# A change to a kernel

A Trainium2 kernel in raw Bass. Each change is traced through the code before it is run; then its result is given, and at the end why.

## The reference

~~~python
import numpy as np
import jax
import jax.numpy as jnp
def _softmax(x, axis=-1):
    return jax.nn.softmax(x, axis=axis)
def _gelu(x):
    return jax.nn.gelu(x, approximate=True)
def _silu(x):
    return jax.nn.silu(x)
def _sigmoid(x):
    return jax.nn.sigmoid(x)
def _layernorm(x, axis=-1, eps=1e-05):
    m = jnp.mean(x, axis=axis, keepdims=True)
    v = jnp.var(x, axis=axis, keepdims=True)
    return (x - m) / jnp.sqrt(v + eps)
def _scatter_add(tgt, idx, src, axis=0):
    return tgt.at[idx].add(src)
def _segment_sum(src, seg, n):
    return jax.ops.segment_sum(src, seg, n)
kernel_name = 'mk_gnn_preln_d2_gnn_r32_5c0507'
def setup_inputs(seed: int=0):
    np.random.seed(seed)
    _w = jnp.asarray
    def _rec_inputs():
        import jax
        import jax.numpy as jnp
        _gk = jax.random.key(seed)
        x = -0.000202 + 1 * jax.random.normal(jax.random.fold_in(_gk, 1), (3125, 64), jnp.float32)
        _s = jax.random.randint(jax.random.fold_in(_gk, 2), (50000,), 0, 3125, jnp.int32)
        _d = jax.random.randint(jax.random.fold_in(_gk, 3), (50000,), 0, 3125, jnp.int32)
        _loop = jnp.arange(3125, dtype=jnp.int32)
        src = jnp.concatenate([_s, _d, _loop])
        dst = jnp.concatenate([_d, _s, _loop])
        _o = jnp.argsort(dst, stable=True)
        src = src[_o]
        dst = dst[_o]
        edge_weight1 = -0.000414295 + 0.999828 * jax.random.normal(jax.random.fold_in(_gk, 13), (103125, 1), jnp.float32)
        return (x, src, dst, edge_weight1)
    x, src, dst, edge_weight1 = _rec_inputs()
    def _L0_gnn_setup():
        import jax, jax.numpy as jnp
        import numpy as np
        N_NODES = 3125
        N_EDGES = 50000
        IN_FEAT = 64
        OUT_FEAT = 64
        key = jax.random.key(seed)
        k1, k2, k3, k4, k5 = jax.random.split(key, 5)
        x = jax.random.normal(k1, (N_NODES, IN_FEAT), dtype=jnp.float32)
        row = jax.random.randint(k2, (N_EDGES,), 0, N_NODES, dtype=jnp.int32)
        col = jax.random.randint(k3, (N_EDGES,), 0, N_NODES, dtype=jnp.int32)
        col = jnp.where(col == row, (col + 1) % N_NODES, col)
        edge_index = jnp.stack([row, col], axis=0)
        W = jax.random.normal(k4, (2, IN_FEAT, OUT_FEAT), dtype=jnp.float32) * 0.05
        b = jax.random.normal(k5, (OUT_FEAT,), dtype=jnp.float32) * 0.05
        return {'x': x, 'edge_index': edge_index, 'W': W, 'b': b}
    _L0_gnn_all = _L0_gnn_setup()
    _L0_gnn_in = {k: v for k, v in _L0_gnn_all.items() if k in ('W', 'b')}
    del _L0_gnn_all
    def _L1_gnn_setup():
        import jax, jax.numpy as jnp
        import numpy as np
        N = 3125
        E = 50000
        H = 64
        T = 2
        def gru_cell(x, h, W_ih_t, W_hh_t, b_ih_t, b_hh_t):
            gi = x @ W_ih_t.T + b_ih_t
            gh = h @ W_hh_t.T + b_hh_t
            ir, iz, inn = jnp.split(gi, 3, axis=1)
            hr, hz, hn = jnp.split(gh, 3, axis=1)
            r = jax.nn.sigmoid(ir + hr)
            z = jax.nn.sigmoid(iz + hz)
            n = jnp.tanh(inn + r * hn)
            return (1.0 - z) * n + z * h
        key = jax.random.key(seed)
        ks = jax.random.split(key, 12)
        hv = jax.random.normal(ks[0], (N, H), dtype=jnp.float32)
        he = jax.random.normal(ks[1], (E, 1), dtype=jnp.float32)
        src = jax.random.randint(ks[2], (E,), 0, N, dtype=jnp.int32)
        dst = jax.random.randint(ks[3], (E,), 0, N, dtype=jnp.int32)
        s_msg = 1.0 / np.sqrt(2 * H + 1)
        W_msg = jax.random.uniform(ks[4], (T, 2 * H, 2 * H + 1), jnp.float32, -s_msg, s_msg)
        b_msg = jax.random.uniform(ks[5], (T, 2 * H), jnp.float32, -s_msg, s_msg)
        s_gru = 1.0 / np.sqrt(H)
        W_ih = jax.random.uniform(ks[6], (T, 3 * H, 2 * H), jnp.float32, -s_gru, s_gru)
        W_hh = jax.random.uniform(ks[7], (T, 3 * H, H), jnp.float32, -s_gru, s_gru)
        b_ih = jax.random.uniform(ks[8], (T, 3 * H), jnp.float32, -s_gru, s_gru)
        b_hh = jax.random.uniform(ks[9], (T, 3 * H), jnp.float32, -s_gru, s_gru)
        return {'hv': hv, 'he': he, 'src': src, 'dst': dst, 'W_msg': W_msg, 'b_msg': b_msg, 'W_ih': W_ih, 'W_hh': W_hh, 'b_ih': b_ih, 'b_hh': b_hh}
    _L1_gnn_all = _L1_gnn_setup()
    _L1_gnn_in = {k: v for k, v in _L1_gnn_all.items() if k in ('W_msg', 'b_msg', 'W_ih', 'W_hh', 'b_ih', 'b_hh')}
    del _L1_gnn_all
    return {'x': x, 'src': src, 'dst': dst, 'edge_weight1': edge_weight1, 'L0_gnn_W': _L0_gnn_in['W'], 'L0_gnn_b': _L0_gnn_in['b'], 'L1_gnn_W_msg': _L1_gnn_in['W_msg'], 'L1_gnn_b_msg': _L1_gnn_in['b_msg'], 'L1_gnn_W_ih': _L1_gnn_in['W_ih'], 'L1_gnn_W_hh': _L1_gnn_in['W_hh'], 'L1_gnn_b_ih': _L1_gnn_in['b_ih'], 'L1_gnn_b_hh': _L1_gnn_in['b_hh']}
def reference(x, src, dst, edge_weight1, L0_gnn_W, L0_gnn_b, L1_gnn_W_msg, L1_gnn_b_msg, L1_gnn_W_ih, L1_gnn_W_hh, L1_gnn_b_ih, L1_gnn_b_hh):
    import jax
    import jax.numpy as jnp
    def _L0_gnn_ref(x, edge_index, W, b):
        import jax, jax.numpy as jnp
        import numpy as np
        N_NODES = 3125
        N_EDGES = 50000
        IN_FEAT = 64
        OUT_FEAT = 64
        row, col = (edge_index[0], edge_index[1])
        ones = jnp.ones((edge_index.shape[1],), dtype=x.dtype)
        deg = jax.ops.segment_sum(ones, row, num_segments=N_NODES)
        dis = jnp.where(deg > 0, jax.lax.rsqrt(jnp.maximum(deg, 1.0)), 0.0)
        w = -(dis[row] * dis[col])
        def prop(h):
            return jax.ops.segment_sum(w[:, None] * h[row], col, num_segments=N_NODES)
        tx0 = x
        tx1 = prop(x)
        out = tx0 @ W[0] + tx1 @ W[1] + b
        return jax.nn.relu(out)
    def _L1_gnn_ref(hv, he, src, dst, W_msg, b_msg, W_ih, W_hh, b_ih, b_hh):
        import jax, jax.numpy as jnp
        import numpy as np
        N = 3125
        E = 50000
        H = 64
        T = 2
        def gru_cell(x, h, W_ih_t, W_hh_t, b_ih_t, b_hh_t):
            gi = x @ W_ih_t.T + b_ih_t
            gh = h @ W_hh_t.T + b_hh_t
            ir, iz, inn = jnp.split(gi, 3, axis=1)
            hr, hz, hn = jnp.split(gh, 3, axis=1)
            r = jax.nn.sigmoid(ir + hr)
            z = jax.nn.sigmoid(iz + hz)
            n = jnp.tanh(inn + r * hn)
            return (1.0 - z) * n + z * h
        n_nodes = hv.shape[0]
        n_rounds = W_msg.shape[0]
        for t in range(n_rounds):
            feat = jnp.concatenate([hv[dst], hv[src], he], axis=1)
            act = feat @ W_msg[t].T + b_msg[t]
            a = jax.ops.segment_sum(act, dst, num_segments=n_nodes)
            hv = gru_cell(a, hv, W_ih[t], W_hh[t], b_ih[t], b_hh[t])
        return hv
    edge_index = jnp.stack([src, dst])
    h = jnp.maximum(_layernorm(x, axis=-1), 0.0)
    x = x + _L0_gnn_ref(h, edge_index, L0_gnn_W, L0_gnn_b)
    h = jnp.maximum(_layernorm(x, axis=-1), 0.0)
    x = x + _L1_gnn_ref(h, edge_weight1, src, dst, L1_gnn_W_msg, L1_gnn_b_msg, L1_gnn_W_ih, L1_gnn_W_hh, L1_gnn_b_ih, L1_gnn_b_hh)
    return x
_drawn_inputs = setup_inputs
def setup_inputs(seed=0):
    import zlib
    import numpy as np
    out = dict(_drawn_inputs(seed))
    spreads = {}
    factors = {'L1_gnn_b_hh': 2.81}
    for name, (base, spread) in spreads.items():
        noise = np.random.default_rng([zlib.crc32(name.encode()), seed]).standard_normal(out[name].shape)
        drawn = base * np.exp(spread * noise) if base else spread * noise
        out[name] = jnp.asarray(drawn.astype(out[name].dtype))
    for name, factor in factors.items():
        out[name] = (out[name] * factor).astype(out[name].dtype)
    return out
~~~

## The kernel

This version passes the check below. Parts that the changes do not touch are left out, as marked.

~~~python
import numpy as np
import concourse.bass as bass
import concourse.mybir as mybir
from concourse.alu_op_type import AluOpType as ALU
F32, BF16, FP16, I32 = mybir.dt.float32, mybir.dt.bfloat16, mybir.dt.float16, mybir.dt.int32
U32 = mybir.dt.uint32
ACT = mybir.ActivationFunctionType
AX = mybir.AxisListType
N, F, E = 3125, 64, 103125
P, NB = 125, 25
EROWS, EP = 125, 825
D = 13
SLOTS = 4
WCAP = 128 * SLOTS
KEYS = D * NB
KPAD = KEYS + 1
NPAIR = -(-N // (2 * D))
PAIRS = 4
TURNS = NPAIR // PAIRS
NW = 2 * NPAIR
NDIF = 5
DC = NW * D
NWT = 256
COUNT_MAX = 256
MAGIC = 1.5 * 2 ** 23
EPS = 1e-5
G, NG = 5, 5
PARTS = 3 * F
SLOT = 256
XW = F + 4
GATES = 4 * F
REC = 4
ACC = F + 2
PH_WORDS = 9010
def build_program(nc, x, src, dst, ew, w0, b0, wmsg, bmsg, wih, whh, bih, bhh, out):
    from contextlib import ExitStack
    ctx = ExitStack()
    sb = lambda name, shape, dt: ctx.enter_context(nc.sbuf_tensor(name, shape, dt))
    sem = lambda name: ctx.enter_context(nc.semaphore(name))
    recs = nc.dram_tensor("edge_records", (E * REC,), F32).ap()
    weight_sums = nc.dram_tensor("weight_sums", (3, DC * NB), F32).ap()
    feat_rows = nc.dram_tensor("feature_rows", (N, F), F32).ap()
    with ctx:
        counts = sb("counts", [128, NB, DC], BF16)
        xs = sb("xs", [P, NB, F], F32)
        state = sb("state", [P, NB, XW], F32)
        ident = sb("ident", [128, 128], F32)
        identb = sb("identb", [128, 128], BF16)
        w01 = sb("w01", [128, F], F32)
        bias0 = sb("bias0", [P, F], F32)
        wc1 = sb("wc1", [128, 2, 3 * F], F32)
        wc2 = sb("wc2", [XW, 2, GATES], F32)
        dis = sb("dis", [P, NB], F32)
        ndis = sb("ndis", [P, NB], F32)
# ... lines 55 to 58 left out
        ps = ctx.enter_context(nc.psum_tensor("ps", [128, 8, 512], F32))
# ... lines 60 to 89 left out
        acc = g_(NB * ACC, parts=P).rearrange("p (b f) -> p b f", f=ACC)
# ... lines 91 to 107 left out
        r_ = Carve(phase[:, :], PH_WORDS)
        parts = [r_((NB * (PARTS + 1) + 1) // 2, dt=BF16)[:, 0:NB * (PARTS + 1)].rearrange(
            "p (b f) -> p b f", f=PARTS + 1) for _ in range(2)]
        x1 = r_(G * 2 * F, parts=P).rearrange("p (b f) -> p b f", f=2 * F)
        x2 = r_(G * XW, parts=P).rearrange("p (b f) -> p b f", f=XW)
        wsums = phase[0:P, r_.at:r_.at + 3 * NB * NB].rearrange("p (k b c) -> p k b c", k=3, b=NB)
        assert 3 * NB * NB <= G * 2 * (P + F)
        xT = r_(G * 2 * P).rearrange("p (b c n) -> p b c n", b=G, c=2)
        rz = r_(G * 2 * F, parts=P).rearrange("p (b f) -> p b f", f=2 * F)
        nn = r_(G * 2 * F, parts=P).rearrange("p (b f) -> p b f", f=2 * F)
        ua = r_(G * F, parts=P).rearrange("p (b f) -> p b f", f=F)
        ub = r_(G * F, parts=P).rearrange("p (b f) -> p b f", f=F)
        stat = r_(4 * G, parts=P).rearrange("p (k b) -> p k b", k=4)
# ... lines 121 to 131 left out
        ps_sum = [ps[:, 3 * k:3 * k + 3, :].rearrange("p a (c f) -> p (a c) f", f=SLOT) for k in range(2)]
        ps_T, ps_G = ps[:, 6, :].rearrange("p (s n) -> p s n", s=4), ps[:, 7, 0:GATES]
# ... lines 134 to 154 left out
        counted = sem("counted")
        state_ready = sem("state_ready")
        sums_ready = sem("sums_ready")
        x1_state, x1_ready = sem("x1_state"), sem("x1_ready")
        trans_done = sem("trans_done")
        trans_out = sem("trans_out")
        gates_done = sem("gates_done")
        gates_out = sem("gates_out")
        tanh_in, tanh_out = sem("tanh_in"), sem("tanh_out")
        var_in, std_out = sem("var_in"), sem("std_out")
        result_ready, stored = sem("result_ready"), sem("stored")
# ... lines 166 to 170 left out
            def link(ins, wait=True):
                count[0] += 1
                ins.then_inc(s, 1)
                if wait:
                    eng.wait_ge(s, count[0])
                return count[0]
# ... lines 177 to 181 left out
        out_v = out.rearrange("(b p) f -> p b f", p=P)
        N_WEIGHTS = 2 + 2 * 7
        def out_count(t, k):
            if isinstance(k, int) and k < 0:
                return out_count(t - 1, k + NB)
            return k + 1 if t == 0 else NB + 2 * NB * (t - 1) + 2 * (k + 1)
        at = {}
        block = ctx.enter_context(nc.Block())
        @block.vector
        def _(v):
# ... lines 192 to 261 left out
            def write_parts(to, gb, source, a):
                hi, mid, lo = (parts[to][0:P, gb, k * F:(k + 1) * F] for k in range(3))
                link(nc.vector.tensor_copy(hi, source))
                link(tt(a, source, hi, ALU.subtract))
                link(nc.vector.tensor_copy(mid, a))
                return tt(lo, a, mid, ALU.subtract)
            def scale_by_degree(fast):
# ... lines 269 to 275 left out
                if not fast:
# ... lines 277 to 279 left out
                for g in range(NG):
                    gb = slice(g * G, (g + 1) * G)
                    link(tt(ub, state[:, gb, 0:F], bc(dis[:, gb], G), ALU.mult))
                    link(write_parts(0, gb, ub, ua))
                for k in range(2):
                    link(nc.vector.memset(parts[k][0:P, :, PARTS:], 1.0))
                at["features", fast] = link.count[0]
            def gathered_sums(k, index, width):
                link(nc.vector.memset(acc[:, :, :], 0.0))
                with v.Fori(0, EP) as r:
                    v.wait_ge(g_in, 48 * (k * EP + r + 1))
                    nc.vector.tensor_copy(g_idf, g_idx[:, index:index + 1]).then_inc(g_hot, 1)
                    v.wait_ge(g_hot, 2 * (k * EP + r) + 1)
                    ts(hot_n, iota_n, g_idf, None, ALU.is_equal).then_inc(g_hot, 1)
                    v.wait_ge(g_summed, k * EP + r + 1)
                    for b in range(4):
                        n = min(7, NB - 7 * b)
                        a = acc[:, 7 * b:7 * b + n, 0:width]
                        s = ps[0:P, b, 0:7 * ACC].rearrange("p (s f) -> p s f", f=ACC)[:, 0:n, 0:width]
                        tt(a, a, s, ALU.add).then_inc(g_added, 1)
                    v.wait_ge(g_added, 4 * (k * EP + r + 1))
            def sums_to_x1(t, g, fast):
                gb = slice(g * G, (g + 1) * G)
                v.wait_ge(x1_state, t * NG + g + 1)
                if fast:
                    v.wait_ge(sums_ready, t * NG + g + 1)
                    s = ps_sum[(t * NG + g) % 2]
                    i = red(ua if t == 0 else x1[:, :, F:], s[0:P, 0:G, 0:PARTS].rearrange("p b (k f) -> p b f k", k=3),
                            AX.X, ALU.add)
                    if t > 0:
                        i.then_inc(x1_ready, 1)
                        return
                    link(i)
                    link(nc.vector.tensor_copy(state[:, gb, F + 1:F + 2], s[0:P, 0:G, PARTS:PARTS + 1]))
                    tt(x1[:, :, F:], ua, bc(ndis[:, gb], G), ALU.mult).then_inc(x1_ready, 1)
                elif t > 0:
                    nc.vector.tensor_copy(x1[:, :, F:], acc[:, gb, 0:F]).then_inc(x1_ready, 1)
                else:
                    link(nc.vector.tensor_copy(state[:, gb, F + 1:F + 2], acc[:, gb, F:F + 1]))
                    link(nc.vector.tensor_copy(state[:, gb, F:F + 1], acc[:, gb, F + 1:F + 2]))
                    tt(x1[:, :, F:], acc[:, gb, 0:F], bc(ndis[:, gb], G), ALU.mult).then_inc(x1_ready, 1)
            def finish_first(g):
                gb = slice(g * G, (g + 1) * G)
                v.wait_ge(gates_out, out_count(0, (g + 1) * G - 1))
                bias = bias0[:, :].unsqueeze(1).broadcast_to([P, G, F])
                link(tt(ua, nn[:, :, 0:F], bias, ALU.add))
                link(stt(xs[:, gb, :], ua, 0.0, xs[:, gb, :], ALU.max, ALU.add))
                link(red(stat[:, 0, :], xs[:, gb, :], AX.X, ALU.add))
                link(ts(stat[:, 1, :], stat[:, 0, :], 1.0 / F, None, ALU.mult))
                link(tt(ua, xs[:, gb, :], bc(stat[:, 1, :], G), ALU.subtract))
                link(tt(ub, ua, ua, ALU.mult))
                link(red(stat[:, 2, :], ub, AX.X, ALU.add))
                ts(stat[:, 2, :], stat[:, 2, :], 1.0 / F, EPS, ALU.mult, ALU.add).then_inc(var_in, 1)
                v.wait_ge(std_out, g + 1)
                link(nc.vector.reciprocal(stat[:, 0, :], stat[:, 3, :]))
                return stt(state[:, gb, 0:F], ua, 0.0, bc(stat[:, 0, :], G), ALU.max, ALU.mult)
            def finish_gru(t, g):
                gb = slice(g * G, (g + 1) * G)
                v.wait_ge(gates_out, out_count(t, (g + 1) * G - 1))
                link(tt(ua, rz[:, :, 0:F], nn[:, :, F:], ALU.mult))
                tt(ua, ua, nn[:, :, 0:F], ALU.add).then_inc(tanh_in, 1)
                v.wait_ge(tanh_out, (t - 1) * NG + g + 1)
                link(tt(ua, state[:, gb, 0:F], ub, ALU.subtract))
                link(tt(ua, ua, rz[:, :, F:], ALU.mult))
                return tt(state[:, gb, 0:F], ua, ub, ALU.add)
            def rounds(t, fast):
                if t == 0 and fast:
                    v.wait_ge(wsum_in, 48)
                    link(red(state[:, :, F:F + 1], wsums.rearrange("p k b c -> p b k c"), AX.XY, ALU.add))
                for g in range(NG + 1):
                    if g < NG:
                        sums_to_x1(t, g, fast)
                    if g == 0:
                        continue
                    gb = slice((g - 1) * G, g * G)
                    i = finish_first(g - 1) if t == 0 else finish_gru(t, g - 1)
                    if t == 2:
                        link(i)
                        tt(xs[:, gb, :], state[:, gb, 0:F], xs[:, gb, :], ALU.add).then_inc(result_ready, 1)
                    elif fast:
                        link(i)
                        i = write_parts((t + 1) % 2, gb, state[:, gb, 0:F], ua)
                    else:
                        link(i)
                        i = nc.vector.tensor_copy(g_rows[:, gb, :], state[:, gb, 0:F])
                    if t < 2:
                        i.then_inc(state_ready, 1)
                        v.wait_ge(state_ready, t * NG + g)
# ... lines 368 to 402 left out
        def _(g):
# ... lines 404 to 428 left out
            def x1_state_half(t, n):
                gb = slice(n * G, (n + 1) * G)
                if t > 0:
                    g.wait_ge(state_ready, (t - 1) * NG + n + 1)
                if t + n > 0:
                    g.wait_ge(trans_done, G * (t * NG + n))
                if t == 0:
                    gp.tensor_copy(x1[:, :, 0:F], state[:, gb, 0:F]).then_inc(x1_state, 1)
                else:
                    link(gp.tensor_copy(x2, state[:, gb, :]))
                    gp.tensor_tensor(x1[:, :, 0:F], state[:, gb, 0:F],
                                     state[:, gb, F + 1:F + 2].broadcast_to([P, G, F]), ALU.mult).then_inc(x1_state, 1)
# ... lines 441 to 482 left out
        def _(a):
# ... lines 484 to 488 left out
            def rounds(fast):
                a.wait_ge(dve, at["degree", fast])
                act(lns[:, 3, :], lns[:, 1, :], ACT.Sqrt).then_inc(actc, 1)
                for t in range(3):
                    for k in range(NB + 1):
                        if k < NB:
                            n, K = k % G, t * NB + k
                            a.wait_ge(trans_done, K + 1)
                            if K >= G:
                                a.wait_ge(gates_done, K - G + 1)
                            nc.scalar.copy(xT[:, n, 0, :], ps_T[:, 0, 0:P]).then_inc(trans_out, 1)
                            if t > 0:
                                nc.scalar.copy(xT[0:XW, n, 1, :], ps_T[0:XW, 1, 0:P]).then_inc(trans_out, 1)
                        if k == 0:
                            continue
                        n, K = (k - 1) % G, t * NB + k - 1
                        a.wait_ge(gates_done, K + 1)
                        if n == 0 and K > 0:
                            if t < 2 or K // G == 2 * NG:
                                a.wait_ge(state_ready, K // G)
                            else:
                                a.wait_ge(result_ready, K // G - 2 * NG)
                        if t == 0:
                            nc.scalar.copy(nn[:, n, 0:F], ps_G[0:P, 0:F]).then_inc(gates_out, 1)
                        else:
                            act(rz[:, n, :], ps_G[0:P, 0:2 * F], ACT.Sigmoid).then_inc(gates_out, 1)
                            nc.scalar.copy(nn[:, n, :], ps_G[0:P, 2 * F:]).then_inc(gates_out, 1)
                        if n == G - 1:
                            if t == 0:
                                a.wait_ge(var_in, K // G + 1)
                                act(stat[:, 3, :], stat[:, 2, :], ACT.Sqrt).then_inc(std_out, 1)
                            else:
                                a.wait_ge(tanh_in, K // G + 1 - NG)
                                act(ub, ua, ACT.Tanh).then_inc(tanh_out, 1)
# ... lines 523 to 559 left out
        def _(pe):
# ... lines 561 to 582 left out
            def after_block(s, t, k):
                if not (t == 0 and isinstance(k, int) and k < 0):
                    pe.wait_ge(s, out_count(t, k))
            def transpose_block(t, g, n):
                if n == 0:
                    pe.wait_ge(x1_ready, t * NG + g + 1)
                after_block(trans_out, t, g * G + n - 1)
                i = nc.tensor.transpose(ps_T[:, 0, 0:P], x1[:, n, :], ident[0:P, 0:P])
                if t > 0:
                    i = nc.tensor.transpose(ps_T[0:XW, 1, 0:P], x2[:, n, :], ident[0:P, 0:P])
                i.then_inc(trans_done, 1)
            def gates_block(t, g, n):
                pe.wait_ge(trans_out, out_count(t, g * G + n))
                after_block(gates_out, t, g * G + n - 1)
                o = ps_G[0:P, :]
                if t == 0:
                    mm(o[:, 0:F], xT[:, n, 0, :], w01[:, :], start=True, stop=True).then_inc(gates_done, 1)
                else:
                    mm(o, xT[0:XW, n, 1, :], wc2[:, t - 1, :], start=True, stop=False, skip_group_check=True)
                    mm(o[:, 0:3 * F], xT[:, n, 0, :], wc1[:, t - 1, :], start=False, stop=True,
                       skip_group_check=True).then_inc(gates_done, 1)
            def group(t, g, odd, main, finish):
                into = ps_sum[(t + odd) % 2]
                width = PARTS + 1 if t == 0 else PARTS
                for n in range(G):
                    if main:
                        if n == 0 and not (t == 0 and isinstance(g, int) and g < 2):
                            pe.wait_ge(x1_ready, t * NG + g - 1)
                        for s in range(NB):
                            last = mm(into[:, n, 0:width], counts[0:P, s, bass.ds((g * G + n) * P, 128)],
                                      parts[t % 2][0:P, s, 0:width], start=(s == 0), stop=(s == NB - 1))
                        if n == G - 1:
                            last.then_inc(sums_ready, 1)
                    if finish:
                        transpose_block(t, g - 1, n)
                        if n > 0:
                            gates_block(t, g - 1, n - 1)
                if finish:
                    gates_block(t, g - 1, G - 1)
            def rounds(t, fast):
                if not fast:
                    for g in range(NG):
                        group(t, g + 1, (g + 1) % 2, False, True)
                    return
                if t == 0:
                    pe.wait_ge(dve, at["features", True])
                else:
                    pe.wait_ge(state_ready, t * NG)
                group(t, 0, 0, True, False)
                with pe.Fori(0, (NG - 1) // 2) as j:
                    group(t, 2 * j + 1, 1, True, True)
                    group(t, 2 * j + 2, 0, True, True)
                group(t, NG, 1, False, True)
            with pe.If(general == 0):
# ... lines 637 to 667 left out
                for t in range(3):
                    rounds(t, True)
            with pe.Else():
                def gathered_sums(k, width):
                    with pe.Fori(0, EP) as r:
                        pe.wait_ge(g_hot, 2 * (k * EP + r + 1))
                        pe.wait_ge(g_in, 48 * (k * EP + r + 1))
                        if k > 0:
                            pe.wait_ge(g_weighed, (k - 1) * EP + r + 1)
                            pe.wait_ge(g_gathered, 16 * ((k - 1) * EP + r + 1))
                        for b in range(NB):
                            last = mm(ps[0:P, b // 7, ACC * (b % 7):ACC * (b % 7) + width], hot_n[:, b * P:(b + 1) * P],
                                      g_msg[:, 0:width], start=True, stop=True)
                        last.then_inc(g_summed, 1)
                gathered_sums(0, 1)
                for t in range(3):
                    gathered_sums(t + 1, ACC)
                    rounds(t, False)
        @block.sync
        def _(sp):
# ... lines 688 to 716 left out
            with sp.If(general == 0):
# ... lines 718 to 727 left out
                def store(i, q, n=2):
                    p, o = PAIRS * i + q, q - n + 1
                    sp.wait_ge(pair_out, 2 * (p + 1))
                    sp.dma_start(weight_sums[:, bass.ds((PAIRS * i + o) * 2 * KEYS, n * 2 * KEYS)],
                                 herows[P:128, o:o + n].rearrange("p q w k -> p (q w k)")).then_inc(wsum_out[q // 2], 16)
                AHEAD = PAIRS - 1
# ... lines 734 to 755 left out
                sp.wait_ge(dve, at["features", True])
# ... lines 757 to 776 left out
            for g in range(NG):
                sp.wait_ge(result_ready, g + 1)
                sp.dma_start(out_v[:, g * G:(g + 1) * G, :], xs[:, g * G:(g + 1) * G, :]).then_inc(stored, 16)
            sp.wait_ge(stored, 16 * NG)
_INS = ["x", "src", "dst", "edge_weight1", "L0_gnn_W", "L0_gnn_b", "L1_gnn_W_msg", "L1_gnn_b_msg",
        "L1_gnn_W_ih", "L1_gnn_W_hh", "L1_gnn_b_ih", "L1_gnn_b_hh"]
def kernel(**inputs):
# ... lines 784 to 787 left out
    for name in _INS:
        a = np.ascontiguousarray(inputs[name])
        arrays[f"in_{name}"] = a
        args.append(nc.dram_tensor(f"in_{name}", a.shape, mybir.dt.from_np(a.dtype), kind="ExternalInput").ap())
    out = nc.dram_tensor("out", (N, F), F32, kind="ExternalOutput").ap()
# ... lines 793 to 795 left out
~~~

## The check

Each version is built for the chip and then run in the instruction-level simulator with its race detector on. The run must end, and the outputs must be finite and agree with the reference within bounds. A version can fail by a data race, a semaphore race, a deadlock, NaN or inf, wrong values, a read of memory that it has not written, or a refusal by the build. The simulator fills memory that was never written with NaN and refuses most reads of bytes that still belong to an earlier tile. The race detector takes semaphore waits and drains, with what follows from them, as order. Queue order serves between TensorE's matmuls and transposes, except in the row-tile case below; on another engine it does not order a compute instruction's write after an earlier compute instruction's read, whatever the distance. It also counts as data races, when nothing orders them, two engines on one PSUM bank and 32-partition quadrant, reads included; two matmuls from different row tiles of one tiling mode into one bank and quadrant; and two Pool instructions in which different Q7 cores both read or both write the same 16 partitions, the cores being counted from each operand's start partition. A wait on an engine's compute instruction covers its earlier compute instructions. Most reads of SBUF or PSUM bytes last written under another tensor's name are refused, padding included.

## Change 1, to the kernel above

~~~diff
--- before.py
+++ after.py
@@ -24,7 +24,8 @@
 COUNT_MAX = 256
 MAGIC = 1.5 * 2 ** 23
 EPS = 1e-5
-G, NG = 5, 5
+GROUPS = [range(0, 4), range(4, 8), range(8, 12), range(12, 16), range(16, 20), range(20, 23), range(23, 25)]
+G, NG = 4, len(GROUPS)
 PARTS = 3 * F
 SLOT = 256
 XW = F + 4
@@ -108,11 +109,12 @@
         r_ = Carve(phase[:, :], PH_WORDS)
         parts = [r_((NB * (PARTS + 1) + 1) // 2, dt=BF16)[:, 0:NB * (PARTS + 1)].rearrange(
             "p (b f) -> p b f", f=PARTS + 1) for _ in range(2)]
-        x1 = r_(G * 2 * F, parts=P).rearrange("p (b f) -> p b f", f=2 * F)
-        x2 = r_(G * XW, parts=P).rearrange("p (b f) -> p b f", f=XW)
+        x1 = [r_(G * 2 * F, parts=P).rearrange("p (b f) -> p b f", f=2 * F) for _ in range(2)]
+        x2 = [r_(G * XW, parts=P).rearrange("p (b f) -> p b f", f=XW) for _ in range(2)]
+        scaled = parts[1].rearrange("p b f -> p (b f)")[0:P, 0:2 * NB * F].bitcast(F32).rearrange("p (b f) -> p b f", f=F)
         wsums = phase[0:P, r_.at:r_.at + 3 * NB * NB].rearrange("p (k b c) -> p k b c", k=3, b=NB)
-        assert 3 * NB * NB <= G * 2 * (P + F)
-        xT = r_(G * 2 * P).rearrange("p (b c n) -> p b c n", b=G, c=2)
+        assert 3 * NB * NB <= 4 * 2 * P + G * 4 * F
+        xT = r_(4 * 2 * P).rearrange("p (b c n) -> p b c n", b=4, c=2)
         rz = r_(G * 2 * F, parts=P).rearrange("p (b f) -> p b f", f=2 * F)
         nn = r_(G * 2 * F, parts=P).rearrange("p (b f) -> p b f", f=2 * F)
         ua = r_(G * F, parts=P).rearrange("p (b f) -> p b f", f=F)
@@ -129,8 +131,9 @@
         ps_deg, ps_misc = ps[:, 4, :], ps[:, 5, :]
         ps_iota = ps[:, 5, 0:P]
         ps_wt = [ps[:, 6, :], ps[:, 7, :]]
-        ps_sum = [ps[:, 3 * k:3 * k + 3, :].rearrange("p a (c f) -> p (a c) f", f=SLOT) for k in range(2)]
-        ps_T, ps_G = ps[:, 6, :].rearrange("p (s n) -> p s n", s=4), ps[:, 7, 0:GATES]
+        ps_sum = [ps[:, 2 * k:2 * k + 2, :].rearrange("p a (c f) -> p (a c) f", f=SLOT) for k in range(2)]
+        ps_T = [ps[:, 4 + k, :].rearrange("p (s n) -> p s n", s=4) for k in range(2)]
+        ps_G = [ps[:, 6 + k, 0:GATES] for k in range(2)]
         tails_set = sem("tails_set")
         dst_in, src_in, wgt_in, x_in = sem("dst_in"), sem("src_in"), sem("wgt_in"), sem("x_in")
         weights_in = sem("weights_in")
@@ -152,6 +155,8 @@
         pair_out = sem("pair_out")
         wsum_out = [sem(f"wsum_out{h}") for h in range(2)]
         wsum_in = sem("wsum_in")
+        scaled_ready = sem("scaled_ready")
+        rounded = sem("rounded")
         counted = sem("counted")
         state_ready = sem("state_ready")
         sums_ready = sem("sums_ready")
@@ -185,6 +190,9 @@
             if isinstance(k, int) and k < 0:
                 return out_count(t - 1, k + NB)
             return k + 1 if t == 0 else NB + 2 * NB * (t - 1) + 2 * (k + 1)
+        def blocks(g):
+            return slice(GROUPS[g][0], GROUPS[g][-1] + 1)
+        halves = [slice(0, 13), slice(13, NB)]
         at = {}
         block = ctx.enter_context(nc.Block())
         @block.vector
@@ -273,16 +281,25 @@
                 link(nc.vector.reciprocal(dis[:, :], lns[:, 3, :]))
                 link(tt(dis[:, :], dis[:, :], lns[:, 2, :], ALU.mult))
                 link(ts(ndis[:, :], dis[:, :], -1.0, None, ALU.mult))
+                if fast:
+                    link(nc.vector.memset(parts[0][0:P, :, PARTS:], 1.0))
                 if not fast:
                     link(tt(g_rows, state[:, :, 0:F], bc(dis[:, :]), ALU.mult))
                     at["features", fast] = link.count[0]
                     return
-                for g in range(NG):
-                    gb = slice(g * G, (g + 1) * G)
-                    link(tt(ub, state[:, gb, 0:F], bc(dis[:, gb], G), ALU.mult))
-                    link(write_parts(0, gb, ub, ua))
-                for k in range(2):
-                    link(nc.vector.memset(parts[k][0:P, :, PARTS:], 1.0))
+                for c in range(2):
+                    gb = halves[c]
+                    tt(scaled[:, gb], state[:, gb, 0:F], bc(dis[:, gb], gb.stop - gb.start), ALU.mult).then_inc(scaled_ready, 1)
+                for k in (1, 2):
+                    for c in range(2):
+                        gb = halves[c]
+                        v.wait_ge(rounded, 2 * (k - 1) + c + 1)
+                        taken = parts[0][0:P, gb, (k - 1) * F:k * F]
+                        if k == 1:
+                            tt(scaled[:, gb], scaled[:, gb], taken, ALU.subtract).then_inc(scaled_ready, 1)
+                        else:
+                            link(tt(parts[0][0:P, gb, 2 * F:PARTS], scaled[:, gb], taken, ALU.subtract))
+                            at["features", fast, c] = link.count[0]
                 at["features", fast] = link.count[0]
             def gathered_sums(k, index, width):
                 link(nc.vector.memset(acc[:, :, :], 0.0))
@@ -299,49 +316,53 @@
                         tt(a, a, s, ALU.add).then_inc(g_added, 1)
                     v.wait_ge(g_added, 4 * (k * EP + r + 1))
             def sums_to_x1(t, g, fast):
-                gb = slice(g * G, (g + 1) * G)
-                v.wait_ge(x1_state, t * NG + g + 1)
+                gb, n, K = blocks(g), len(GROUPS[g]), t * NG + g
+                x = x1[K % 2][:, 0:n, F:]
+                v.wait_ge(x1_state, K + 1)
                 if fast:
-                    v.wait_ge(sums_ready, t * NG + g + 1)
-                    s = ps_sum[(t * NG + g) % 2]
-                    i = red(ua if t == 0 else x1[:, :, F:], s[0:P, 0:G, 0:PARTS].rearrange("p b (k f) -> p b f k", k=3),
+                    v.wait_ge(sums_ready, K + 1)
+                    s = ps_sum[K % 2]
+                    u = ua[:, 0:n]
+                    i = red(u if t == 0 else x, s[0:P, 0:n, 0:PARTS].rearrange("p b (k f) -> p b f k", k=3),
                             AX.X, ALU.add)
                     if t > 0:
                         i.then_inc(x1_ready, 1)
                         return
                     link(i)
-                    link(nc.vector.tensor_copy(state[:, gb, F + 1:F + 2], s[0:P, 0:G, PARTS:PARTS + 1]))
-                    tt(x1[:, :, F:], ua, bc(ndis[:, gb], G), ALU.mult).then_inc(x1_ready, 1)
+                    link(nc.vector.tensor_copy(state[:, gb, F + 1:F + 2], s[0:P, 0:n, PARTS:PARTS + 1]))
+                    tt(x, u, bc(ndis[:, gb], n), ALU.mult).then_inc(x1_ready, 1)
                 elif t > 0:
-                    nc.vector.tensor_copy(x1[:, :, F:], acc[:, gb, 0:F]).then_inc(x1_ready, 1)
+                    nc.vector.tensor_copy(x, acc[:, gb, 0:F]).then_inc(x1_ready, 1)
                 else:
                     link(nc.vector.tensor_copy(state[:, gb, F + 1:F + 2], acc[:, gb, F:F + 1]))
                     link(nc.vector.tensor_copy(state[:, gb, F:F + 1], acc[:, gb, F + 1:F + 2]))
-                    tt(x1[:, :, F:], acc[:, gb, 0:F], bc(ndis[:, gb], G), ALU.mult).then_inc(x1_ready, 1)
+                    tt(x, acc[:, gb, 0:F], bc(ndis[:, gb], n), ALU.mult).then_inc(x1_ready, 1)
             def finish_first(g):
-                gb = slice(g * G, (g + 1) * G)
-                v.wait_ge(gates_out, out_count(0, (g + 1) * G - 1))
-                bias = bias0[:, :].unsqueeze(1).broadcast_to([P, G, F])
-                link(tt(ua, nn[:, :, 0:F], bias, ALU.add))
-                link(stt(xs[:, gb, :], ua, 0.0, xs[:, gb, :], ALU.max, ALU.add))
-                link(red(stat[:, 0, :], xs[:, gb, :], AX.X, ALU.add))
-                link(ts(stat[:, 1, :], stat[:, 0, :], 1.0 / F, None, ALU.mult))
-                link(tt(ua, xs[:, gb, :], bc(stat[:, 1, :], G), ALU.subtract))
-                link(tt(ub, ua, ua, ALU.mult))
-                link(red(stat[:, 2, :], ub, AX.X, ALU.add))
-                ts(stat[:, 2, :], stat[:, 2, :], 1.0 / F, EPS, ALU.mult, ALU.add).then_inc(var_in, 1)
+                gb, n = blocks(g), len(GROUPS[g])
+                v.wait_ge(gates_out, out_count(0, GROUPS[g][-1]))
+                bias = bias0[:, :].unsqueeze(1).broadcast_to([P, n, F])
+                a, b, st = ua[:, 0:n], ub[:, 0:n], stat[:, :, 0:n]
+                link(tt(a, nn[:, 0:n, 0:F], bias, ALU.add))
+                link(stt(xs[:, gb, :], a, 0.0, xs[:, gb, :], ALU.max, ALU.add))
+                link(red(st[:, 0, :], xs[:, gb, :], AX.X, ALU.add))
+                link(ts(st[:, 1, :], st[:, 0, :], 1.0 / F, None, ALU.mult))
+                link(tt(a, xs[:, gb, :], bc(st[:, 1, :], n), ALU.subtract))
+                link(tt(b, a, a, ALU.mult))
+                link(red(st[:, 2, :], b, AX.X, ALU.add))
+                ts(st[:, 2, :], st[:, 2, :], 1.0 / F, EPS, ALU.mult, ALU.add).then_inc(var_in, 1)
                 v.wait_ge(std_out, g + 1)
-                link(nc.vector.reciprocal(stat[:, 0, :], stat[:, 3, :]))
-                return stt(state[:, gb, 0:F], ua, 0.0, bc(stat[:, 0, :], G), ALU.max, ALU.mult)
+                link(nc.vector.reciprocal(st[:, 0, :], st[:, 3, :]))
+                return stt(state[:, gb, 0:F], a, 0.0, bc(st[:, 0, :], n), ALU.max, ALU.mult)
             def finish_gru(t, g):
-                gb = slice(g * G, (g + 1) * G)
-                v.wait_ge(gates_out, out_count(t, (g + 1) * G - 1))
-                link(tt(ua, rz[:, :, 0:F], nn[:, :, F:], ALU.mult))
-                tt(ua, ua, nn[:, :, 0:F], ALU.add).then_inc(tanh_in, 1)
+                gb, n = blocks(g), len(GROUPS[g])
+                v.wait_ge(gates_out, out_count(t, GROUPS[g][-1]))
+                a, b = ua[:, 0:n], ub[:, 0:n]
+                link(tt(a, rz[:, 0:n, 0:F], nn[:, 0:n, F:], ALU.mult))
+                tt(a, a, nn[:, 0:n, 0:F], ALU.add).then_inc(tanh_in, 1)
                 v.wait_ge(tanh_out, (t - 1) * NG + g + 1)
-                link(tt(ua, state[:, gb, 0:F], ub, ALU.subtract))
-                link(tt(ua, ua, rz[:, :, F:], ALU.mult))
-                return tt(state[:, gb, 0:F], ua, ub, ALU.add)
+                link(tt(a, state[:, gb, 0:F], b, ALU.subtract))
+                link(tt(a, a, rz[:, 0:n, F:], ALU.mult))
+                return tt(state[:, gb, 0:F], a, b, ALU.add)
             def rounds(t, fast):
                 if t == 0 and fast:
                     v.wait_ge(wsum_in, 48)
@@ -351,14 +372,14 @@
                         sums_to_x1(t, g, fast)
                     if g == 0:
                         continue
-                    gb = slice((g - 1) * G, g * G)
+                    gb = blocks(g - 1)
                     i = finish_first(g - 1) if t == 0 else finish_gru(t, g - 1)
                     if t == 2:
                         link(i)
                         tt(xs[:, gb, :], state[:, gb, 0:F], xs[:, gb, :], ALU.add).then_inc(result_ready, 1)
                     elif fast:
                         link(i)
-                        i = write_parts((t + 1) % 2, gb, state[:, gb, 0:F], ua)
+                        i = write_parts((t + 1) % 2, gb, state[:, gb, 0:F], ua[:, 0:len(GROUPS[g - 1])])
                     else:
                         link(i)
                         i = nc.vector.tensor_copy(g_rows[:, gb, :], state[:, gb, 0:F])
@@ -427,17 +448,17 @@
             g.wait_ge(starts_ready, 2)
             general = g.value_load(flag_i[0:1, 0:1], min_val=0, max_val=1)
             def x1_state_half(t, n):
-                gb = slice(n * G, (n + 1) * G)
+                gb, size, K = blocks(n), len(GROUPS[n]), t * NG + n
                 if t > 0:
                     g.wait_ge(state_ready, (t - 1) * NG + n + 1)
-                if t + n > 0:
-                    g.wait_ge(trans_done, G * (t * NG + n))
+                if K >= 2:
+                    g.wait_ge(trans_done, NB * ((K - 2) // NG) + GROUPS[(K - 2) % NG][-1] + 1)
                 if t == 0:
-                    gp.tensor_copy(x1[:, :, 0:F], state[:, gb, 0:F]).then_inc(x1_state, 1)
+                    gp.tensor_copy(x1[K % 2][:, 0:size, 0:F], state[:, gb, 0:F]).then_inc(x1_state, 1)
                 else:
-                    link(gp.tensor_copy(x2, state[:, gb, :]))
-                    gp.tensor_tensor(x1[:, :, 0:F], state[:, gb, 0:F],
-                                     state[:, gb, F + 1:F + 2].broadcast_to([P, G, F]), ALU.mult).then_inc(x1_state, 1)
+                    link(gp.tensor_copy(x2[K % 2][:, 0:size], state[:, gb, :]))
+                    gp.tensor_tensor(x1[K % 2][:, 0:size, 0:F], state[:, gb, 0:F],
+                                     state[:, gb, F + 1:F + 2].broadcast_to([P, size, F]), ALU.mult).then_inc(x1_state, 1)
             base = link.count[0]
             with g.If(general == 0):
                 def take(i, q, first=False):
@@ -486,40 +507,54 @@
             act(lns[:, 3, :], lns[:, 2, :], ACT.Sqrt).then_inc(actc, 1)
             a.wait_ge(starts_ready, 2)
             general = a.value_load(flag_i[0:1, 0:1], min_val=0, max_val=1)
+            def transposes_out(t, k):
+                K = t * NB + k
+                a.wait_ge(trans_done, K + 1)
+                if K >= 4:
+                    a.wait_ge(gates_done, K - 3)
+                nc.scalar.copy(xT[:, K % 4, 0, :], ps_T[K % 2][:, 0, 0:P]).then_inc(trans_out, 1)
+                if t > 0:
+                    nc.scalar.copy(xT[0:XW, K % 4, 1, :], ps_T[K % 2][0:XW, 1, 0:P]).then_inc(trans_out, 1)
+            def gates_to_sbuf(t, g, k):
+                n, K = k - GROUPS[g][0], t * NB + k
+                a.wait_ge(gates_done, K + 1)
+                if n == 0 and t * NG + g > 0:
+                    if t < 2 or g == 0:
+                        a.wait_ge(state_ready, t * NG + g)
+                    else:
+                        a.wait_ge(result_ready, g)
+                if t == 0:
+                    nc.scalar.copy(nn[:, n, 0:F], ps_G[K % 2][0:P, 0:F]).then_inc(gates_out, 1)
+                else:
+                    act(rz[:, n, :], ps_G[K % 2][0:P, 0:2 * F], ACT.Sigmoid).then_inc(gates_out, 1)
+                    nc.scalar.copy(nn[:, n, :], ps_G[K % 2][0:P, 2 * F:]).then_inc(gates_out, 1)
+            def group_function(t, g):
+                n = len(GROUPS[g])
+                if t == 0:
+                    a.wait_ge(var_in, g + 1)
+                    act(stat[:, 3, 0:n], stat[:, 2, 0:n], ACT.Sqrt).then_inc(std_out, 1)
+                else:
+                    a.wait_ge(tanh_in, (t - 1) * NG + g + 1)
+                    act(ub[:, 0:n], ua[:, 0:n], ACT.Tanh).then_inc(tanh_out, 1)
             def rounds(fast):
                 a.wait_ge(dve, at["degree", fast])
                 act(lns[:, 3, :], lns[:, 1, :], ACT.Sqrt).then_inc(actc, 1)
+                if fast:
+                    for k in range(2):
+                        for c in range(2):
+                            a.wait_ge(scaled_ready, 2 * k + c + 1)
+                            act(parts[0][0:P, halves[c], k * F:(k + 1) * F], scaled[:, halves[c]], ACT.Copy).then_inc(rounded, 1)
                 for t in range(3):
-                    for k in range(NB + 1):
-                        if k < NB:
-                            n, K = k % G, t * NB + k
-                            a.wait_ge(trans_done, K + 1)
-                            if K >= G:
-                                a.wait_ge(gates_done, K - G + 1)
-                            nc.scalar.copy(xT[:, n, 0, :], ps_T[:, 0, 0:P]).then_inc(trans_out, 1)
-                            if t > 0:
-                                nc.scalar.copy(xT[0:XW, n, 1, :], ps_T[0:XW, 1, 0:P]).then_inc(trans_out, 1)
-                        if k == 0:
-                            continue
-                        n, K = (k - 1) % G, t * NB + k - 1
-                        a.wait_ge(gates_done, K + 1)
-                        if n == 0 and K > 0:
-                            if t < 2 or K // G == 2 * NG:
-                                a.wait_ge(state_ready, K // G)
-                            else:
-                                a.wait_ge(result_ready, K // G - 2 * NG)
-                        if t == 0:
-                            nc.scalar.copy(nn[:, n, 0:F], ps_G[0:P, 0:F]).then_inc(gates_out, 1)
-                        else:
-                            act(rz[:, n, :], ps_G[0:P, 0:2 * F], ACT.Sigmoid).then_inc(gates_out, 1)
-                            nc.scalar.copy(nn[:, n, :], ps_G[0:P, 2 * F:]).then_inc(gates_out, 1)
-                        if n == G - 1:
-                            if t == 0:
-                                a.wait_ge(var_in, K // G + 1)
-                                act(stat[:, 3, :], stat[:, 2, :], ACT.Sqrt).then_inc(std_out, 1)
-                            else:
-                                a.wait_ge(tanh_in, K // G + 1 - NG)
-                                act(ub, ua, ACT.Tanh).then_inc(tanh_out, 1)
+                    for g in range(NG):
+                        for n, k in enumerate(GROUPS[g]):
+                            transposes_out(t, k)
+                            if k > 0:
+                                last = GROUPS[g - (n == 0)][-1]
+                                gates_to_sbuf(t, g - (n == 0), k - 1)
+                                if k - 1 == last:
+                                    group_function(t, g - 1)
+                    gates_to_sbuf(t, NG - 1, NB - 1)
+                    group_function(t, NG - 1)
             with a.If(general == 0):
                 a.wait_ge(tables_made, 4)
                 act(ps_iota, iota_s[:, 0:P], ACT.Copy).then_inc(iota_ready, 1)
@@ -581,58 +616,75 @@
             pe.wait_ge(starts_ready, 2)
             general = pe.value_load(flag_i[0:1, 0:1], min_val=0, max_val=1)
             def after_block(s, t, k):
-                if not (t == 0 and isinstance(k, int) and k < 0):
+                if not (t == 0 and k < 0):
                     pe.wait_ge(s, out_count(t, k))
-            def transpose_block(t, g, n):
+            def transpose_block(t, k):
+                g = [k in blocks_of for blocks_of in GROUPS].index(True)
+                n, K = k - GROUPS[g][0], t * NG + g
                 if n == 0:
-                    pe.wait_ge(x1_ready, t * NG + g + 1)
-                after_block(trans_out, t, g * G + n - 1)
-                i = nc.tensor.transpose(ps_T[:, 0, 0:P], x1[:, n, :], ident[0:P, 0:P])
+                    pe.wait_ge(x1_ready, K + 1)
+                after_block(trans_out, t, k - 2)
+                into = ps_T[(t * NB + k) % 2]
+                i = nc.tensor.transpose(into[:, 0, 0:P], x1[K % 2][:, n, :], ident[0:P, 0:P])
                 if t > 0:
-                    i = nc.tensor.transpose(ps_T[0:XW, 1, 0:P], x2[:, n, :], ident[0:P, 0:P])
+                    i = nc.tensor.transpose(into[0:XW, 1, 0:P], x2[K % 2][:, n, :], ident[0:P, 0:P])
                 i.then_inc(trans_done, 1)
-            def gates_block(t, g, n):
-                pe.wait_ge(trans_out, out_count(t, g * G + n))
-                after_block(gates_out, t, g * G + n - 1)
-                o = ps_G[0:P, :]
+            def gates_block(t, k):
+                pe.wait_ge(trans_out, out_count(t, k))
+                after_block(gates_out, t, k - 2)
+                K = t * NB + k
+                o, x = ps_G[K % 2][0:P, :], xT[:, K % 4]
                 if t == 0:
-                    mm(o[:, 0:F], xT[:, n, 0, :], w01[:, :], start=True, stop=True).then_inc(gates_done, 1)
+                    mm(o[:, 0:F], x[:, 0, :], w01[:, :], start=True, stop=True).then_inc(gates_done, 1)
                 else:
-                    mm(o, xT[0:XW, n, 1, :], wc2[:, t - 1, :], start=True, stop=False, skip_group_check=True)
-                    mm(o[:, 0:3 * F], xT[:, n, 0, :], wc1[:, t - 1, :], start=False, stop=True,
+                    mm(o, x[0:XW, 1, :], wc2[:, t - 1, :], start=True, stop=False, skip_group_check=True)
+                    mm(o[:, 0:3 * F], x[:, 0, :], wc1[:, t - 1, :], start=False, stop=True,
                        skip_group_check=True).then_inc(gates_done, 1)
-            def group(t, g, odd, main, finish):
-                into = ps_sum[(t + odd) % 2]
-                width = PARTS + 1 if t == 0 else PARTS
-                for n in range(G):
-                    if main:
-                        if n == 0 and not (t == 0 and isinstance(g, int) and g < 2):
-                            pe.wait_ge(x1_ready, t * NG + g - 1)
-                        for s in range(NB):
-                            last = mm(into[:, n, 0:width], counts[0:P, s, bass.ds((g * G + n) * P, 128)],
-                                      parts[t % 2][0:P, s, 0:width], start=(s == 0), stop=(s == NB - 1))
-                        if n == G - 1:
-                            last.then_inc(sums_ready, 1)
-                    if finish:
-                        transpose_block(t, g - 1, n)
-                        if n > 0:
-                            gates_block(t, g - 1, n - 1)
-                if finish:
-                    gates_block(t, g - 1, G - 1)
-            def rounds(t, fast):
-                if not fast:
-                    for g in range(NG):
-                        group(t, g + 1, (g + 1) % 2, False, True)
-                    return
+            def step(t, k):
+                transpose_block(t, k)
+                if k > 0:
+                    gates_block(t, k - 1)
+            def sums(t, g, k, sources):
+                n, width = k - GROUPS[g][0], PARTS + 1 if t == 0 else PARTS
+                for s in sources:
+                    last = mm(ps_sum[(t * NG + g) % 2][:, n, 0:width], counts[0:P, s, k * P:k * P + 128],
+                              parts[t % 2][0:P, s, 0:width], start=(s == 0 and n % 2 == 0), stop=(s == NB - 1),
+                              skip_group_check=True)
+                if k == GROUPS[g][-1] and sources[-1] == NB - 1:
+                    last.then_inc(sums_ready, 1)
+            def first_group(t):
+                if t > 0:
+                    pe.wait_ge(x1_ready, t * NG - 1)
+                    pe.wait_ge(state_ready, t * NG - 2)
+                else:
+                    pe.wait_ge(dve, at["features", True, 0])
+                known = range(0, GROUPS[NG - 2][0]) if t > 0 else range(0, halves[1].start)
+                tail = GROUPS[NG - 1]
+                for n, k in enumerate(GROUPS[0]):
+                    sums(t, 0, k, known)
+                    if t > 0 and n < len(tail):
+                        step(t - 1, tail[n])
+                    if t > 0 and n == len(tail):
+                        gates_block(t - 1, NB - 1)
                 if t == 0:
                     pe.wait_ge(dve, at["features", True])
-                else:
-                    pe.wait_ge(state_ready, t * NG)
-                group(t, 0, 0, True, False)
-                with pe.Fori(0, (NG - 1) // 2) as j:
-                    group(t, 2 * j + 1, 1, True, True)
-                    group(t, 2 * j + 2, 0, True, True)
-                group(t, NG, 1, False, True)
+                    for k in GROUPS[0]:
+                        sums(t, 0, k, range(halves[1].start, NB))
+                    return
+                for g in (NG - 2, NG - 1):
+                    pe.wait_ge(state_ready, (t - 1) * NG + g + 1)
+                    for k in GROUPS[0]:
+                        sums(t, 0, k, GROUPS[g])
+            def other_group(t, g):
+                if t * NG + g >= 2:
+                    pe.wait_ge(x1_ready, t * NG + g - 1)
+                before = GROUPS[g - 1]
+                for n, k in enumerate(GROUPS[g]):
+                    sums(t, g, k, range(NB))
+                    if n < len(before):
+                        step(t, before[n])
+                for k in before[len(GROUPS[g]):]:
+                    step(t, k)
             with pe.If(general == 0):
                 pe.wait_ge(tails_set, 4)
                 mm(ps_deg[:, 0:KEYS], identb[:, :], zeros[:, 0:KEYS], start=True, stop=False, skip_group_check=True)
@@ -666,7 +718,12 @@
                 mm(ps_deg[:, 0:KEYS], identb[:, :], zeros[:, 0:KEYS], start=False, stop=True,
                    skip_group_check=True).then_inc(counted, 1)
                 for t in range(3):
-                    rounds(t, True)
+                    first_group(t)
+                    for g in range(1, NG):
+                        other_group(t, g)
+                for k in GROUPS[NG - 1]:
+                    step(2, k)
+                gates_block(2, NB - 1)
             with pe.Else():
                 def gathered_sums(k, width):
                     with pe.Fori(0, EP) as r:
@@ -682,7 +739,9 @@
                 gathered_sums(0, 1)
                 for t in range(3):
                     gathered_sums(t + 1, ACC)
-                    rounds(t, False)
+                    for k in range(NB):
+                        step(t, k)
+                    gates_block(t, NB - 1)
         @block.sync
         def _(sp):
             sp.wait_ge(tails_set, 1)
@@ -753,7 +812,7 @@
                     store(p // PAIRS, p % PAIRS + n - 1, n=n)
                 for h in range(2):
                     sp.wait_ge(wsum_out[h], 16 * (TURNS + (NPAIR % PAIRS > 2 * h)))
-                sp.wait_ge(dve, at["features", True])
+                sp.wait_ge(counted, 1)
                 for k in range(3):
                     sp.dma_start(wsums[:, k], weight_sums[k, 0:N * NB].rearrange("(b p c) -> p b c", p=P, c=NB)
                                  ).then_inc(wsum_in, 16)
@@ -776,7 +835,7 @@
                         sp.dma_start(g_wgt, ew[bass.ds(r * P, P), :]).then_inc(g_in, 16)
             for g in range(NG):
                 sp.wait_ge(result_ready, g + 1)
-                sp.dma_start(out_v[:, g * G:(g + 1) * G, :], xs[:, g * G:(g + 1) * G, :]).then_inc(stored, 16)
+                sp.dma_start(out_v[:, blocks(g), :], xs[:, blocks(g), :]).then_inc(stored, 16)
             sp.wait_ge(stored, 16 * NG)
 _INS = ["x", "src", "dst", "edge_weight1", "L0_gnn_W", "L0_gnn_b", "L1_gnn_W_msg", "L1_gnn_b_msg",
         "L1_gnn_W_ih", "L1_gnn_W_hh", "L1_gnn_b_ih", "L1_gnn_b_hh"]
~~~

### Trace

1. The diff, in order.
   - `GROUPS` has sizes 4,4,4,4,4,3,2, and `G, NG = 4, 7`.
   - `x1` and `x2` get two buffers each, `scaled` aliases `parts[1]`, and `xT` gets 4 slots. `wsums` moves.
   - PSUM: `ps_sum` takes banks 0-1 and 2-3, `ps_T` banks 4 and 5, `ps_G` banks 6 and 7.
   - New semaphores are `scaled_ready` and `rounded`.
   - Vector: the first split alternates with ScalarE by halves 0:13 and 13:25, and all group code takes variable sizes.
   - Pool: waits for group K-2 instead of K-1.
   - ScalarE: the loop is split into three helpers plus the rounding.
   - PE: static `step`, `sums`, `first_group` and `other_group`, with `start` only for even `n`.
   - Sync: the `wsums` load waits for `counted`, and stores go by `blocks(g)`.

2. Space in words. `parts` takes 2*2413=4826, `x1` 1024 (5850), `x2` 544 (6394), `xT` 1000 (7394), `rz` 512, `nn` 512 (8418), `ua` and `ub` 512 (8930), `stat` 16 (8946). The limit is 9010. `wsums` is 6394..8269, and its assert reads 1875 <= 1000+1024. `scaled` needs 3200 bf16 of the 4825, and its start at word 2413 is aligned for F32. All of it lies in `phase`, so no other tensor name is involved.

3. Does `start=(s == 0 and n % 2 == 0)` lose a partial sum? Slots are 256 fp32, two per bank. Block n=0 clears bank 0 at s=0. Block n=1 never clears, finds its columns 256..448 clear and overwrites at s=0, then adds. n=2 clears the next bank. The Trainium skill's PSUM page allows exactly this: `first_mm` only on the first matmul in the bank, with disjoint columns. In `first_group` all four blocks run `known` first and later sources have s>0, so no further clear occurs. The group of 3 uses n=0,1 and n=2, the group of 2 one bank. The sums stay intact.

4. Are `ps_sum` banks reused too early? Group K waits `x1_ready` >= K-1, which means group K-2 has been read. `first_group(1)` waits 6, that is groups 0..5, and K=7 shares banks with K=5. Vector reads group 6 in the other pair (banks 0-1) while PE writes banks 2-3. No bank is shared.

5. `ps_T` and `ps_G` by block parity. Block K waits `out_count(t, k - 2)`. For t=0, k=2 it is 1. For t=1, k=0 it is `out_count(0, 23)`=24; for t=2, k=0 it is 25+48=73, and t=1 adds two per block, so it agrees. `xT[K % 4]` is rewritten after `gates_done` K-3, which covers block K-4. With K=4 that is 1. The last, K=74, waits 71. Correct.

6. The new split. `scaled_ready` runs 1,2 (products), 3,4 (after removing hi). ScalarE waits 1,2,3,4 and raises `rounded` 1..4. Vector's first subtract waits `rounded` 1, which implies `scaled_ready` 1, so its own product is complete and ScalarE's read is over. The lo subtract for half 0 waits 3, which implies `scaled_ready` 3. PE then waits `at["features", True, 0]` and reads sources 0..12. Hi and mid come through `rounded` 3, lo through the link, and the ones column through an earlier linked memset. The second half waits for the final count.

7. `parts[1]` no longer gets its ones column. Is that column read? `width` is PARTS+1 only when t == 0, which uses `parts[0]`. t=1 reads `parts[1]` with width 192. `write_parts` fills all three thirds of every group first. No unwritten read. Group 0 of `parts[1]` overwrites `scaled` only after Vector's linked last subtract.

8. `x1[K % 2]` on Pool. K=0 and 1 have no visible `trans_done` wait. K=2 waits 0+3+1=4, all of group 0. K=7 waits group 5, 22+1=23. K=8 waits 25. K=20 has K-2=18: 50+19+1=70. Vector fills the other half after `x1_state` K+1, and PE after `x1_ready`. The Pool lines before the first call are left out.

9. Does `rounds` in ScalarE agree? At k=4 (g=1, n=0) it copies transposes of 4, then `gates_to_sbuf(t, 0, 3)` and `group_function(t, 0)`. At n>0, `last` is the group's end and cannot equal k-1. The tail handles block 24 and group 6. The n=0 guard waits `state_ready` t*7+g; at t=2, g=0 it is 14, then `result_ready` g. The Vector's reads of `nn`, `rz` and `stat` for the previous group are over by then.

10. Can PE, ScalarE and Vector wait in a circle? In `other_group(t, 2)` PE steps blocks 4..7. Step 4 needs x1 of group 1, whose `sums_ready` came in the preceding group. ScalarE at block 4 waits `var_in` 1, which Vector reaches after `sums_to_x1` of group 1 and `gates_out` of block 3, computed in step 4. Nothing in it needs sums of group 2. In `other_group(t, 6)` the blocks 23,24 pair with steps 20,21 and the remainder loop adds 22.

11. The round boundary. `first_group(1)` waits `state_ready` 5, groups 0..4, so sources 0..19 match `known`. State of group 4 needs gates of block 19, made in step 20 already. Steps 23 and 24 follow n=0,1 and `gates_block(0, 24)` n=2. `state_ready` 6 needs gates of 22 (step 23), 7 needs gates of 24. Both precede the waits. After t=2 the extra steps 23, 24 and the last gates finish it. No cycle.

12. Are `parts` overwritten while PE reads? Vector writes `parts[(t+1)%2]` for group 0 after `sums_ready` t*7+2, which covers every matmul of round t-1. In round 0, from group 2 on, `ua` is reused by the next reduction only after the wait on `state_ready`.

13. Sync now loads `wsums` after `counted`. Does it hit Vector's split? The split touches `parts`, words below 4826, and no longer uses `ua` or `ub`. `wsums` is 6394..8269. The stores are awaited through `wsum_out`, and PE's counting reads end at `counted`. Whether a left-out Vector or ScalarE line of the counting or degree part still touches those words in partitions 0..124 cannot be seen (partly left out: scale_by_degree, evacuate, differences). The reduction of `wsums` precedes `x1_ready` 1, hence before ScalarE writes `xT`.

14. Legality. ScalarE writes bf16 to SBUF, not PSUM. Pool touches only SBUF. Matmul columns end at 24*125+128=3128 of DC=3146. Vector reads one PSUM input. Stores raise `stored` 7 times and the wait is 112. The general branch runs `step` for 25 blocks plus a last `gates_block`, consistent with the counts.

15. Weighing: no printed line yields a fault. The riskiest new access is the earlier `wsums` DMA, closed as far as visible by `sp.wait_ge(counted, 1)` together with the `wsum_out` waits. Next comes Pool's early write of `x1[1]`, whose first guard is unseen. The forecast is a pass, with a data race in `phase` as the main alternative.

Verdict before the run: it passes the check (chance of passing: 76 in 100).

### Result

The version passed the check.

## Why change 1 passed

A near version gave wrong values:

~~~text
output 0 (3125, 64): relative error 1.264e-01 (under 2e-2 is asked for); farthest at (61, 62): 4.039739608764648 for 8.779510498046875
~~~

From that version to this one:

~~~diff
--- before.py
+++ after.py
@@ -646,8 +646,9 @@
                     gates_block(t, k - 1)
             def sums(t, g, k, sources):
+                n, width = k - GROUPS[g][0], PARTS + 1 if t == 0 else PARTS
                 for s in sources:
-                    width = PARTS + 1 if t == 0 else PARTS
-                    last = mm(ps_sum[(t * NG + g) % 2][:, k - GROUPS[g][0], 0:width], counts[0:P, s, k * P:k * P + 128],
-                              parts[t % 2][0:P, s, 0:width], start=(s == 0), stop=(s == NB - 1), skip_group_check=True)
+                    last = mm(ps_sum[(t * NG + g) % 2][:, n, 0:width], counts[0:P, s, k * P:k * P + 128],
+                              parts[t % 2][0:P, s, 0:width], start=(s == 0 and n % 2 == 0), stop=(s == NB - 1),
+                              skip_group_check=True)
                 if k == GROUPS[g][-1] and sources[-1] == NB - 1:
                     last.then_inc(sums_ready, 1)
~~~

The fragile place is `first_group`. It opens four accumulation groups at once, one per block of `GROUPS[0]`. Each gets its `known` sources first, and the rest (from source 13 at t=0, from 20 later) only after all four have begun. With `SLOT = 256`, blocks n=0 and n=1 share one 2 KiB bank, and n=2 and n=3 the next.

The deciding rule is the Trainium skill's PSUM page: a `first_mm` matmul clears the `has_written` bits of the whole bank in the quadrants it writes, so another open group's next matmul overwrites its partial sum. `start=(s == 0 and n % 2 == 0)` leaves one clear per bank, issued first. The odd block finds its disjoint columns clear, overwrites at s=0, then adds.

The near version had `start=(s == 0)`. Block 1's start cleared block 0's bits, so block 0's later sources replaced the earlier partial sum; block 2 suffered likewise from block 3. `skip_group_check=True` stood in both versions. The message reports finite wrong values, farthest at (61, 62), and row 61 lies in block 0 (rows 0 to 124).

`other_group` is safe under either form, because each block finishes before the next starts. The same order protected `start=(s == 0)` in the kernel before the change.

On a chip. No chip run of this version is shown, and a pass in the simulator leaves that open.

The trace in hindsight. The forecast was right. Step 3 decided it: it asked whether `start` loses a partial sum and closed that with one clear per bank, disjoint columns, and no further clear for s>0 in `first_group`, which is what the near run confirms.

The recount gives 8946 of 9010 words, `wsums` at 6394..8269, waits 24 and 73, Pool waits 23, 25 and 70, and column end 3128 of 3146.

Step 13, on left-out users of the `wsums` words, and step 8, on the Pool lines before the first `x1` write, rested partly on unseen code. The pass settles both for the simulator only.

To carry over. When a change splits a PSUM accumulation so that several groups stay open together, map each group to its 2 KiB bank and check that only the first matmul issued there, per bank and quadrant, carries `start`.
